# Moving the third key-projection job from the prologue into the attention loop, with the slot tables rebuilt

A Trainium2 kernel in raw Bass for eight cores, reviewed for correctness before it was run.

## The reference

~~~python
import numpy as np
import jax
import jax.numpy as jnp
def _softmax(x, axis=-1):
    return jax.nn.softmax(x, axis=axis)
def _gelu(x):
    return jax.nn.gelu(x, approximate=True)
def _silu(x):
    return jax.nn.silu(x)
def _sigmoid(x):
    return jax.nn.sigmoid(x)
def _layernorm(x, axis=-1, eps=1e-5):
    m = jnp.mean(x, axis=axis, keepdims=True)
    v = jnp.var(x, axis=axis, keepdims=True)
    return (x - m) / jnp.sqrt(v + eps)
def _scatter_add(tgt, idx, src, axis=0):
    return tgt.at[idx].add(src)
def _segment_sum(src, seg, n):
    return jax.ops.segment_sum(src, seg, n)
kernel_name = 'mk_hybrid_d1_jaxref_1024_7cc195'
def setup_inputs(seed: int = 0):
    np.random.seed(seed)
    _w = jnp.asarray
    def _L0_attn_a_setup():
        import jax, jax.numpy as jnp
        import numpy as np
        D = 1024
        def _bind(a, b):
            return jnp.fft.irfft(jnp.fft.rfft(a, axis=-1) * jnp.fft.rfft(b, axis=-1), n=a.shape[-1], axis=-1)
        def _unbind(s, q):
            return jnp.fft.irfft(jnp.fft.rfft(s, axis=-1) * jnp.conj(jnp.fft.rfft(q, axis=-1)), n=q.shape[-1], axis=-1)
        key = jax.random.key(seed)
        ks = jax.random.split(key, 7)
        scale = 1.0 / np.sqrt(D)
        x = jax.random.normal(ks[0], (4, 4096, D), dtype=jnp.float32)
        Wq = jax.random.normal(ks[1], (D, D), dtype=jnp.float32) * scale
        Wk = jax.random.normal(ks[2], (D, D), dtype=jnp.float32) * scale
        Wv = jax.random.normal(ks[3], (D, D), dtype=jnp.float32) * scale
        bq = jnp.zeros((D,), jnp.float32)
        bk = jnp.zeros((D,), jnp.float32)
        bv = jnp.zeros((D,), jnp.float32)
        return {'x': x, 'Wq': Wq, 'bq': bq, 'Wk': Wk, 'bk': bk, 'Wv': Wv, 'bv': bv}
    _L0_attn_a_in = _L0_attn_a_setup()
    def _L0_attn_b_setup():
        import jax, jax.numpy as jnp
        import numpy as np
        DIM = 1024
        HEADS = 16
        HEAD_DIM = DIM // HEADS
        THRESH = 0.29514
        SHARP = 15.0
        LN_EPS = 1e-05
        NORM_EPS = 1e-12
        def _l2norm(t):
            n = jnp.sqrt(jnp.sum(t * t, axis=-1, keepdims=True))
            return t / jnp.maximum(n, NORM_EPS)
        key = jax.random.key(seed)
        ks = jax.random.split(key, 8)
        s = 1.0 / np.sqrt(DIM)
        sg = 1.0 / np.sqrt(HEAD_DIM)
        return {'x': jax.random.normal(ks[0], (2, 2048, DIM), dtype=jnp.float32), 'Wq': jax.random.uniform(ks[1], (DIM, DIM), jnp.float32, -s, s), 'Wk': jax.random.uniform(ks[2], (DIM, DIM), jnp.float32, -s, s), 'Wv': jax.random.uniform(ks[3], (DIM, DIM), jnp.float32, -s, s), 'gq': jax.random.uniform(ks[4], (HEAD_DIM,), jnp.float32, -sg, sg), 'gk': jax.random.uniform(ks[5], (HEAD_DIM,), jnp.float32, -sg, sg), 'Wo': jax.random.uniform(ks[6], (DIM, DIM), jnp.float32, -s, s), 'bo': jax.random.uniform(ks[7], (DIM,), jnp.float32, -s, s), 'ln_w': jnp.ones((DIM,), jnp.float32), 'ln_b': jnp.zeros((DIM,), jnp.float32)}
    _L0_attn_b_in = _L0_attn_b_setup()
    def _L0_ffn_setup():
        import jax, jax.numpy as jnp
        import numpy as np
        TOP_K = 2
        key = jax.random.key(seed)
        k1, k2, k3, k4 = jax.random.split(key, 4)
        B_, S, D = (4, 8192, 1024)
        E, R = (8, 16)
        x = jax.random.normal(k1, (B_, S, D), dtype=jnp.float32)
        Wg = jax.random.normal(k2, (D, E), dtype=jnp.float32) * 0.02
        A = jax.random.normal(k3, (E, D, R), dtype=jnp.float32) * 0.02
        Bm = jax.random.normal(k4, (E, R, D), dtype=jnp.float32) * 0.02
        return {'x': x, 'Wg': Wg, 'A': A, 'B': Bm}
    _L0_ffn_in = _L0_ffn_setup()
    _d = {
        "L0_attn_a_x": _L0_attn_a_in["x"],
        "L0_attn_a_Wq": _L0_attn_a_in["Wq"],
        "L0_attn_a_bq": _L0_attn_a_in["bq"],
        "L0_attn_a_Wk": _L0_attn_a_in["Wk"],
        "L0_attn_a_bk": _L0_attn_a_in["bk"],
        "L0_attn_a_Wv": _L0_attn_a_in["Wv"],
        "L0_attn_a_bv": _L0_attn_a_in["bv"],
        "L0_attn_b_Wq": _L0_attn_b_in["Wq"],
        "L0_attn_b_Wk": _L0_attn_b_in["Wk"],
        "L0_attn_b_Wv": _L0_attn_b_in["Wv"],
        "L0_attn_b_gq": _L0_attn_b_in["gq"],
        "L0_attn_b_gk": _L0_attn_b_in["gk"],
        "L0_attn_b_Wo": _L0_attn_b_in["Wo"],
        "L0_attn_b_bo": _L0_attn_b_in["bo"],
        "L0_attn_b_ln_w": _L0_attn_b_in["ln_w"],
        "L0_attn_b_ln_b": _L0_attn_b_in["ln_b"],
        "L0_ffn_Wg": _L0_ffn_in["Wg"],
        "L0_ffn_A": _L0_ffn_in["A"],
        "L0_ffn_B": _L0_ffn_in["B"],
    }
    _x0 = _d["L0_attn_a_x"]
    _d["L0_attn_a_x"] = jax.random.normal(jax.random.fold_in(jax.random.key(seed), 1), (8, 2048, 1024), dtype=_x0.dtype)
    del _x0
    return _d
def reference(L0_attn_a_x, L0_attn_a_Wq, L0_attn_a_bq, L0_attn_a_Wk, L0_attn_a_bk, L0_attn_a_Wv, L0_attn_a_bv, L0_attn_b_Wq, L0_attn_b_Wk, L0_attn_b_Wv, L0_attn_b_gq, L0_attn_b_gk, L0_attn_b_Wo, L0_attn_b_bo, L0_attn_b_ln_w, L0_attn_b_ln_b, L0_ffn_Wg, L0_ffn_A, L0_ffn_B):
    def _L0_attn_a_ref(x, Wq, bq, Wk, bk, Wv, bv):
        import jax, jax.numpy as jnp
        import numpy as np
        D = 1024
        def _bind(a, b):
            return jnp.fft.irfft(jnp.fft.rfft(a, axis=-1) * jnp.fft.rfft(b, axis=-1), n=a.shape[-1], axis=-1)
        def _unbind(s, q):
            return jnp.fft.irfft(jnp.fft.rfft(s, axis=-1) * jnp.conj(jnp.fft.rfft(q, axis=-1)), n=q.shape[-1], axis=-1)
        q = jnp.einsum('bsd,de->bse', x, Wq) + bq
        k = jnp.einsum('bsd,de->bse', x, Wk) + bk
        v = jnp.einsum('bsd,de->bse', x, Wv) + bv
        x_k = _bind(k, v)
        s = jnp.sum(x_k, axis=1, keepdims=True)
        out = _unbind(s, q)
        return out
    def _L0_attn_b_ref(x, Wq, Wk, Wv, gq, gk, Wo, bo, ln_w, ln_b):
        import jax, jax.numpy as jnp
        import numpy as np
        DIM = 1024
        HEADS = 16
        HEAD_DIM = DIM // HEADS
        THRESH = 0.29514
        SHARP = 15.0
        LN_EPS = 1e-05
        NORM_EPS = 1e-12
        def _l2norm(t):
            n = jnp.sqrt(jnp.sum(t * t, axis=-1, keepdims=True))
            return t / jnp.maximum(n, NORM_EPS)
        B, T, D = x.shape
        mu = jnp.mean(x, axis=-1, keepdims=True)
        var = jnp.mean((x - mu) ** 2, axis=-1, keepdims=True)
        x_norm = (x - mu) / jnp.sqrt(var + LN_EPS) * ln_w + ln_b
        def split_heads(t):
            return t.reshape(B, T, HEADS, HEAD_DIM).transpose(0, 2, 1, 3)
        q = _l2norm(split_heads(x_norm @ Wq))
        k = _l2norm(split_heads(x_norm @ Wk))
        v = split_heads(x @ Wv)
        align = jnp.einsum('bhtd,bhsd->bhts', q, k)
        resonance = jax.nn.sigmoid((align - THRESH) * SHARP)
        gate_q = jnp.einsum('bhtd,d->bht', q, gq)
        gate_k = jnp.einsum('bhsd,d->bhs', k, gk)
        modulation = resonance * gate_q[..., :, None] * gate_k[..., None, :]
        collapse = jnp.einsum('bhts,bhsd->bhtd', modulation, v)
        collapse = collapse.transpose(0, 2, 1, 3).reshape(B, T, D)
        return collapse @ Wo + bo
    def _L0_ffn_ref(x, Wg, A, B):
        import jax, jax.numpy as jnp
        import numpy as np
        TOP_K = 2
        D = x.shape[-1]
        E = Wg.shape[-1]
        xs = x.reshape(-1, D)
        gate_logits = xs @ Wg
        topw, sel = jax.lax.top_k(gate_logits, TOP_K)
        topw = jax.nn.softmax(topw.astype(jnp.float32), axis=-1).astype(x.dtype)
        cw = jnp.sum(jax.nn.one_hot(sel, E, dtype=x.dtype) * topw[..., None], axis=1)
        h = jnp.einsum('td,edr->ter', xs, A)
        hw = h * cw[..., None]
        out = jnp.einsum('ter,erd->td', hw, B)
        return out.reshape(x.shape)
    x = L0_attn_a_x
    x = x + _L0_attn_a_ref(_layernorm(x, axis=-1), L0_attn_a_Wq, L0_attn_a_bq, L0_attn_a_Wk, L0_attn_a_bk, L0_attn_a_Wv, L0_attn_a_bv)
    x = x + _L0_ffn_ref(_layernorm(x, axis=-1), L0_ffn_Wg, L0_ffn_A, L0_ffn_B)
    x = x + _L0_attn_b_ref(_layernorm(x, axis=-1), L0_attn_b_Wq, L0_attn_b_Wk, L0_attn_b_Wv, L0_attn_b_gq, L0_attn_b_gk, L0_attn_b_Wo, L0_attn_b_bo, L0_attn_b_ln_w, L0_attn_b_ln_b)
    x = x + _L0_ffn_ref(_layernorm(x, axis=-1), L0_ffn_Wg, L0_ffn_A, L0_ffn_B)
    return x
~~~

## The kernel before

This version passed the check below.

Parts that the change does not touch are left out, as marked.

~~~python
from collections import namedtuple
import numpy as np
import concourse.bass as bass
import concourse.mybir as mybir
from concourse.bass_utils import run_bass_kernel_spmd
from concourse.ap import AP
F32 = mybir.dt.float32
BF16 = mybir.dt.bfloat16
AF = mybir.ActivationFunctionType
ALU = mybir.AluOpType
AX = mybir.AxisListType
D = 1024
DC = 8
H = 16
HP = 8
HD = 64
NE = 8
NR = 16
T = 2048
TC = 16
THRESH = 0.29514
SHARP = 15.0
EPS = 1e-5
AWN = NE * NR + NE
XS = 5
def Sems(nc, stage, names):
    return namedtuple(stage, names)(*[nc.alloc_semaphore(f"{stage}_{n}")
                                      for n in names.split()])
def build_core():
    nc = bass.Bass("TRN2", target_bir_lowering=False)
    dram = {"x": nc.dram_tensor("x", [T, D], F32, kind="ExternalInput")}
    for nm, shp in [("aWq", [D, D]), ("aWk", [D, D]), ("aWv", [D, D]),
# ... lines 33 to 37 left out
        dram[nm] = nc.dram_tensor(nm, shp, F32, kind="ExternalInput")
    dy = nc.dram_tensor("y", [T, D], F32, kind="ExternalOutput")
    dskew = nc.dram_tensor("skew", [128 * 2177], BF16, kind="Internal")
    ds3 = nc.dram_tensor("s3", [3 * D], BF16, kind="Internal")
    drn = nc.dram_tensor("rn", [24 * 4096], F32, kind="Internal")
    dxb1 = nc.dram_tensor("xb1", [T, D], F32, kind="Internal")
    def xrows(dt_, tc):
        return dt_.ap()[128 * tc:128 * (tc + 1), :]
    ones_row = nc.alloc_sbuf_tensor([1, 512], BF16)
    ones_col = nc.alloc_sbuf_tensor([128, 1], BF16)
    ident = nc.alloc_sbuf_tensor([128, 128], BF16)
    identf = nc.alloc_sbuf_tensor([128, 128], F32)
    lnwc = nc.alloc_sbuf_tensor([128, DC], F32)
    lnbc = nc.alloc_sbuf_tensor([128, DC], F32)
    lnbh = nc.alloc_sbuf_tensor([128, DC], BF16)
    qkb = nc.alloc_sbuf_tensor([128, 2 * DC], F32)
    mhalf = nc.alloc_sbuf_tensor([128, 1], F32)
    mvB = nc.alloc_sbuf_tensor([128, 2 * TC], F32)
    mvC = nc.alloc_sbuf_tensor([128, 2 * TC], F32)
    mvD = nc.alloc_sbuf_tensor([128, 2 * TC], F32)
    veps = nc.alloc_sbuf_tensor([128, TC], F32)
    rsB = nc.alloc_sbuf_tensor([128, TC], F32)
    nmB = nc.alloc_sbuf_tensor([128, TC], F32)
    rsD = nc.alloc_sbuf_tensor([128, TC], F32)
    nmD = nc.alloc_sbuf_tensor([128, TC], F32)
    w2C = nc.alloc_sbuf_tensor([128, 2 * TC], F32)
    r2C = nc.alloc_sbuf_tensor([128, 2 * TC], F32)
    nmC = nc.alloc_sbuf_tensor([128, TC], F32)
    swC = nc.alloc_sbuf_tensor([128, TC], F32)
    cfac = nc.alloc_sbuf_tensor([128, TC], F32)
    m8 = nc.alloc_sbuf_tensor([128, 2 * 8], F32)
    nsum = nc.alloc_sbuf_tensor([128, 2], F32)
    sg8 = nc.alloc_sbuf_tensor([128, 2 * 8], F32)
    cw8 = nc.alloc_sbuf_tensor([128, 2 * 8], F32)
    AW = nc.alloc_sbuf_tensor([128, DC * AWN], BF16)
    B_all = nc.alloc_sbuf_tensor([128, D], BF16)
    gq2 = nc.alloc_sbuf_tensor([128, 2], BF16)
    E2C = nc.alloc_sbuf_tensor([128, 2], F32)
    E2b = nc.alloc_sbuf_tensor([128, 2], BF16)
    rr = nc.alloc_sbuf_tensor([128, 2 * 32], F32)
    graw = nc.alloc_sbuf_tensor([128, 2 * 32], F32)
    gat = nc.alloc_sbuf_tensor([128, 32], F32)
    rT = nc.alloc_sbuf_tensor([32, 2 * 128], F32)
    gk2 = nc.alloc_sbuf_tensor([128, 2], BF16)
    gcol = nc.alloc_sbuf_tensor([128, 2], F32)
    usumb = nc.alloc_sbuf_tensor([128, DC], BF16)
    bqcol = nc.alloc_sbuf_tensor([128, DC], BF16)
    ntok = nc.alloc_sbuf_tensor([1, 1], BF16)
    st6 = nc.alloc_sbuf_tensor([128, 2 * 12], F32)
    scf1 = nc.alloc_sbuf_tensor([128, 1024], F32)
    scb1 = nc.alloc_sbuf_tensor([128, 1024], BF16)
    xt = nc.alloc_sbuf_tensor([128, XS * 1024], F32)
    brow = nc.alloc_sbuf_tensor([1, D], BF16)
    Wb0 = nc.alloc_sbuf_tensor([128, DC * 1024], BF16)
    fmA = nc.alloc_sbuf_tensor([128, DC * T], BF16)
    act2 = nc.alloc_sbuf_tensor([128, TC * 1024], BF16)
    Wb1 = nc.alloc_sbuf_tensor([128, DC * 1024], BF16)
    act1 = nc.alloc_sbuf_tensor([128, TC * 1024], BF16)
    act3 = nc.alloc_sbuf_tensor([128, TC * 1024], BF16)
    colT = act2
    RB = AP(xt.ap().tensor, 0, [[XS * 1024, 128], [1, 2048]]).bitcast(BF16)
    Rb = xt[:, 2048:5120]
    wst = AP(act3.ap().tensor, 8192, [[TC * 1024, 128], [1, 4096]]).bitcast(F32)
    xnb = AP(scf1.ap().tensor, 0, [[1024, 128], [1, 1024]]).bitcast(BF16)
    wub = act3[:, 12288:14336]
    Qcirc = act3[:, 14336:16384]
    open_ = []
    def salloc(shape, dt_):
        g_ = nc.sbuf_tensor(shape, dt_)
        open_.append(g_)
        handle = g_.__enter__()
        return handle
    def sfree_all():
        while open_:
            open_.pop().__exit__(None, None, None)
    srow = salloc([1, D], BF16)
    bkrow = salloc([1, D], BF16)
    plrow = salloc([1, D], BF16)
    gch = salloc([128, 1024], BF16)
    rdb = salloc([128, 1024], BF16)
    sfree_all()
    xab = salloc([128, 2 * 1024], BF16)
    xaT = salloc([128, 2 * 1024], BF16)
    hwb = salloc([128, 2 * 128], BF16)
    hwT = salloc([128, 2 * 128], BF16)
    sfree_all()
    sqb = salloc([128, 8 * 512], BF16)
    bvb = scf1
    scf2 = AP(scb1.ap().tensor, 0, [[1024, 128], [1, 1024]]).bitcast(F32)
    ured = scf2[:, 0:DC * TC]
    usum = scf2[:, DC * TC:DC * TC + DC]
    bqcrow = scb1[0:1, 0:D]
    def wrow(m):
        return AP(Wb0.ap().tensor, 2048 * m, [[DC * 1024, 128], [1, 2048]]).bitcast(F32)
    bo_all = wrow(0)
    pA = nc.alloc_psum_tensor([128, 1024], F32)
    pB = nc.alloc_psum_tensor([128, 1024], F32)
    pP1 = nc.alloc_psum_tensor([128, 1024], F32)
    pP2 = nc.alloc_psum_tensor([128, 1024], F32)
    pAb = AP(pA.ap().tensor, 0, [[1024, 128], [1, 1024]]).bitcast(BF16)
    pBb = AP(pB.ap().tensor, 0, [[1024, 128], [1, 1024]]).bitcast(BF16)
    pTb = AP(pP2.ap().tensor, 0, [[1024, 128], [1, 1024]]).bitcast(BF16)
    pEb = AP(pP1.ap().tensor, 0, [[1024, 128], [1, 1024]]).bitcast(BF16)
    pH = pP2[:, 512:512 + AWN]
    pW = pTb[:, 1536:1664]
    pCol = pP2[:, 896:896 + DC]
    def psab(i):
        return pA if i % 2 == 0 else pB
    def score_ps(i):
        return (pA, pB, pP1)[i % 3]
    pS = pP2[:, 0:512]
    pF = pP2[:, 512:1024]
    SROW = ((pA, 0), (pB, 0), (pP1, 0), (pP2, 0), (pA, 0), (pA, 512), (pB, 0), (pB, 512))
    def s_psum(r):
        ps, o = SROW[r]
        return ps[:, o:o + 1024 - 128 * r]
    def s_row(r):
        return act2[:, 1024 * r + 128 * r:1024 * (r + 1)]
    def s_left(r):
        return AP(act2.ap().tensor, 1024 * (r + 1) + 128 * r,
                  [[TC * 1024, 128], [1024, 7 - r], [1, 128]])
    def l_psum(r):
        o = 1024 * (r % 2)
        return pEb[:, o:o + 128 * (7 - r)]
    def prow(j):
        return act2[:, 8192 + 1024 * j:8192 + 1024 * (j + 1)]
    def wq_psum(g):
        o = 1024 * (g % 2)
        return (pAb if g % 4 < 2 else pBb)[:, o:o + 1024]
    def rotated(ic, nn):
        a = (512 * nn - 128 * ic) % 1024
        w = min(512, 1024 - a)
        return ((0, a, w),) if w == 512 else ((0, a, w), (w, 0, 512 - w))
    def block_at(b):
        if b < 16:
            hp, q = b // 2, b % 2
        else:
            hp, q = b % HP, 2 + (b - 16) // HP
        return hp, T * hp + 512 * q
    JOBS = [jb for hp in range(HP) for jb in (("K", hp), ("A", hp))]
    JOBS += [("B", hp) for hp in range(HP)]
    NJ = len(JOBS)
    CHUNKS = [(j, c) for j in range(NJ) for c in range(4 if JOBS[j][0] == "K" else 2)]
    NCH = len(CHUNKS)
    END = [sum(4 if kind == "K" else 2 for kind, _ in JOBS[:j + 1]) for j in range(NJ)]
    PRE = END[JOBS.index(("K", 2))]
    JPRE = 4
    ROW0 = 9
    ROWC = [CHUNKS.index((JOBS.index(("A", hp)), c)) for c in range(2)
            for hp in range(4, HP)]
    INS = [n for n in range(PRE, NCH) if n not in ROWC]
    def job_tiles(j):
        return 16 if JOBS[j][0] == "K" else 8
    def job_ended(n):
        return [j for j in range(JPRE, NJ) if END[j] == n]
    def chunk_dst(n):
        j, c = CHUNKS[n]
        kind, hp = JOBS[j]
        o = T * hp + 512 * c + (1024 if kind == "B" else 0)
        return (act3 if kind == "K" else act2)[:, o:o + 512]
    def chunk_bias(n):
        kind, hp = JOBS[CHUNKS[n][0]]
        return qkb[:, hp:hp + 1] if kind == "K" else qkb[:, DC + hp:DC + hp + 1]
    def chunk_sq(n):
        return sqb[:, 512 * (n % 8):512 * (n % 8) + 512]
    def chunk_ps(n):
        if n >= PRE:
            return pF
        return psab(n // 2)[:, 512 * (n % 2):512 * (n % 2) + 512]
    def chunk_rb(n):
        j, c = CHUNKS[n]
        o = 512 * c + (0 if JOBS[j][0] == "K" else 2048)
        return Rb[:, o:o + 512]
    CHUNK_AT, SQ_AT, GATE_AT, TURN_AT = {}, {JPRE: 1}, {JPRE: 2}, {2: 0, 3: 0}
    slot = 3
    for n_ in INS:
        j_, c_ = CHUNKS[n_]
        CHUNK_AT[n_] = slot
        slot += 2
        if 10 <= j_ <= 2 * HP:
            sums = j_ - 2 + c_ if c_ < 2 else 0
        else:
            sums = j_ - 1 if c_ == 0 and j_ > JPRE + 1 else 0
        if sums:
            SQ_AT[sums], GATE_AT[sums], TURN_AT[sums - 1] = slot, slot + 1, slot + 1
            slot += 2 if sums < 8 else 3
    SQ_AT[NJ - 1], GATE_AT[NJ - 1], TURN_AT[NJ - 2] = slot + 1, slot + 2, slot + 2
    TURN_AT[NJ - 1] = slot + 5
    SCALE_AT = {n_: TURN_AT[j_] + 7 + c_ + (4 if j_ == 3 else 0)
                for n_, (j_, c_) in enumerate(CHUNKS) if j_ >= 2}
    def turn_ps(j):
        o = 256 if j == 3 else 128
        return pF[0:32, o:o + 128]
    def before(at, p):
        return sum(q < p for q in at.values())
    SCALED = {0: 2, 4: 3, 8: 4, 12: 5, 16: 6}
    SCALED.update({2 * TC * hp: END[JOBS.index(("A", hp))] for hp in range(1, HP)})
    SCALED.update({TC * (2 * HP + hp): END[JOBS.index(("B", hp))] for hp in range(HP)})
    KIN = 12
    P0 = 141
    def d_tp(k):
        return pTb[:, 1024:2048] if k < KIN else pEb[:, 0:1024]
    def d_h(k):
        return (pP2 if k < KIN else pP1)[:, 512:512 + AWN]
    def d_hs(k):
        return half(scf2, k, 256)[:, 0:AWN] if k < KIN else d_h(k)
    def d_w(k):
        return (pTb if k < KIN else pEb)[:, 1536:1664]
    su = Sems(nc, "setup", "v id pool g gq0 gq1 gk0 gk1")
    wl = Sems(nc, "wload", "aWk aWv aWq abk abv bvb abq bWv bWo bbo")
    wf = Sems(nc, "wfold", "lw lb bb ld0 ld1 fold copy mm acc")
    fw = Sems(nc, "ffnw", "wg wa wb")
    lnA = Sems(nc, "lnA", "ld0 ld1 ld2 ld3 ld4 st rt app mm ev us")
    sg = Sems(nc, "gramS", "row left ea ev")
    gp = Sems(nc, "gramP", "mm ev lmm lev")
    gh = Sems(nc, "gramH", "mm ea ev wr")
    sk = Sems(nc, "skew", "rd mm ea ev s3 circ")
    wq = Sems(nc, "wqT", "mm ea ev")
    mp = Sems(nc, "mproj", "mm ev bmm bev")
    lnA_ld = (lnA.ld0, lnA.ld1, lnA.ld2, lnA.ld3, lnA.ld4)
    ao = Sems(nc, "aout", "mm ev ld0 ld1 ld2 ld3 ld4")
    FFSEM = "st rt app tp xe hm gd gs hw tw we om oe"
    ffB = Sems(nc, "ffB", FFSEM + " st0 st1 st2 st3 st4")
    lnC = Sems(nc, "lnC", "st rt app mm ev")
    bv = Sems(nc, "bv", "mm ev")
    pr = Sems(nc, "prep", "rj re pj sq ce sp ss sg cl gr rt tr te wr rk rq nm vs")
    at = Sems(nc, "att", "al sg av g0 g1 ev")
    wo = Sems(nc, "wo", "mm bo ev")
    ffD = Sems(nc, "ffD", FFSEM + " he ld0 ld1 ld2 ld3 ld4 st0 st1 st2 st3 st4")
    ao_ld = (ao.ld0, ao.ld1, ao.ld2, ao.ld3, ao.ld4)
    ffB_st = (ffB.st0, ffB.st1, ffB.st2, ffB.st3, ffB.st4)
    ffD_ld = (ffD.ld0, ffD.ld1, ffD.ld2, ffD.ld3, ffD.ld4)
    ffD_st = (ffD.st0, ffD.st1, ffD.st2, ffD.st3, ffD.st4)
    at_g = (at.g0, at.g1)
    def xrow(k):
        return xt[:, 1024 * (k % XS):1024 * (k % XS) + 1024]
    def xdslot(k):
        return k % 4 if k < TC - 1 else 4
    def xdrow(k):
        m = xdslot(k)
        return xrow(2 + m) if m < 3 else wrow(m - 2)
    def gqs(b):
        return scf1[:, 512 * (b % 2):512 * (b % 2) + 512]
    def half(buf, k, n=1024):
        return buf[:, n * (k % 2):n * (k % 2) + n]
    def pool_prog(g):
        n = 0
        def fence(instr):
            nonlocal n
            n += 1
            instr.then_inc(su.g, 1)
            g.wait_ge(su.g, n)
        ordered = 0
        def in_order(instr):
            nonlocal ordered
            ordered += 1
            instr.then_inc(su.pool, 1)
            g.wait_ge(su.pool, ordered)
        def wload(dst, name, sem):
            g.dma_start(
                out=dst[:, 0:DC * 1024].rearrange("p (ch e) -> p ch e", ch=DC),
                in_=AP(dram[name], 0,
                       [[1024, 128], [128 * 1024, DC], [1, 1024]])).then_inc(sem, 16)
        def bload(name, sem, row=brow):
            g.dma_start(out=row[0:1, 0:D],
                        in_=dram[name].ap()[None, :]).then_inc(sem, 16)
        def norm_root(st, rt, mv, rs_, nm_, k):
            g.wait_ge(st, k + 1)
            in_order(g.tensor_scalar(veps[:, k:k + 1], mv[:, 2 * k + 1:2 * k + 2], EPS,
                                     None, ALU.add))
            in_order(g.tensor_tensor(rs_[:, k:k + 1], veps[:, k:k + 1], mhalf[:],
                                     ALU.pow))
            g.tensor_scalar(nm_[:, k:k + 1], mv[:, 2 * k:2 * k + 1], -1.0,
                            rs_[:, k:k + 1], ALU.mult, ALU.mult).then_inc(rt, 1)
        bload("abv", wl.abv)
        bload("abk", wl.abk, bkrow)
        g.dma_start(out=bvb[:], in_=AP(dram["abv"], 0, [[0, 128], [1, D]])
                    ).then_inc(wl.bvb, 16)
        fence(g.memset(ident[:], 0.0))
        fence(g.memset(mhalf[:], -0.5))
        g.affine_select(out=ident[:], in_=ident[:],
                        compare_op=ALU.not_equal, fill=1.0, base=0,
                        pattern=[[-1, 128]], channel_multiplier=1).then_inc(su.id, 1)
        for k in range(TC):
            norm_root(lnA.st, lnA.rt, mvB, rsB, nmB, k)
            if k == 10:
                wload(Wb0, "aWv", wl.aWv)
            elif k == 13:
                wload(Wb1, "aWk", wl.aWk)
        wload(act3, "aWq", wl.aWq)
        g.dma_start(out=bqcol[:], in_=AP(dram["abq"], 0, [[1, 128], [128, DC]]),
                    allow_slow_non_contiguous=True).then_inc(wl.abq, 16)
        g.wait_ge(lnA.us, 1)
        s0, s1 = scf2[:, 256:384], scf2[:, 384:512]
        s2 = s0
        fence(g.iota(s0[:, 0:2], pattern=[[-64, 2]], base=0,
# ... lines 334 to 406 left out
        def job_root(j):
# ... lines 408 to 410 left out
            root = g.tensor_tensor(v_, v_, AP(mhalf.ap().tensor, 0, [[1, 128], [0, m]]),
                                   ALU.pow)
            if JOBS[j][0] == "K":
                root.then_inc(pr.rt, 1)
            else:
                in_order(root)
        def job_gate(j):
# ... lines 418 to 420 left out
            root = AP(rr.ap().tensor, 32 * (j % 2), [[64, 128], [1, m], [m, 2]])
            if JOBS[j][0] == "K":
                g.wait_ge(pr.rt, j + 1)
                if j >= 2:
# ... lines 425 to 438 left out
        def square(n):
            if n in ROWC:
                g.wait_ge(pr.re, len(ROWC))
            else:
                g.wait_ge(pr.ce, INS.index(n) + 1)
            g.wait_ge(pr.ss, CHUNKS[n - 8][0] + 1)
            g.tensor_tensor(chunk_sq(n), chunk_dst(n), chunk_dst(n), ALU.mult
                            ).then_inc(pr.sp, 1)
        def bo_add(k):
            g.wait_ge(ffD_ld[xdslot(k)], 16 * (k // 4 + 1) if k < TC - 1 else 16)
            g.tensor_tensor(xdrow(k), xdrow(k), bo_all, ALU.add).then_inc(wo.bo, 1)
        for hp in range(JPRE // 2):
            job_root(2 * hp)
            job_gate(2 * hp)
# ... lines 453 to 455 left out
        for p in range(P0):
            for n in INS:
                if CHUNK_AT[n] + 1 == p:
                    square(n)
                    if n + 1 in ROWC:
                        square(n + 1)
                        square(n + 2)
                    if n + 1 == END[JOBS.index(("K", HP - 1))]:
                        g.wait_ge(pr.pj, PRE + INS.index(n) + 1)
                        wload(Wb1, "bWo", wl.bWo)
            for j in range(JPRE, NJ):
                if SQ_AT[j] == p:
                    job_root(j)
                if GATE_AT[j] == p:
                    job_gate(j)
                    if JOBS[j][0] == "A":
                        v_scale(JOBS[j][1])
        g.wait_ge(wl.bbo, 16)
        bo_add(0)
# ... lines 475 to 484 left out
    SETUP_G = 11
    def sync_prog(y):
# ... lines 487 to 541 left out
        def spread(j):
            key, w = JOBS[j][0] == "K", 128 * job_tiles(j)
            y.wait_ge(pr.te, j + 1)
            y.dma_start(out=AP(drn, 4096 * j, [[128, 32], [1, 128]]),
                        in_=half(rT, j, 128)).then_inc(pr.wr, 16)
            y.wait_ge(pr.wr, 16 * (j + 1))
            if j >= 2:
                prev = j - 2 if j < 2 * HP else j - 1
                y.wait_ge(pr.nm, max(END[prev], 6))
            o = 0 if key else 2048
            for a in range(2):
# ... lines 553 to 573 left out
        for p in range(16 * TC):
            for j in range(2, NJ):
                if TURN_AT[j] == p:
                    spread(j)
            if p % 8 == 1 and 9 <= p < 8 * 31:
                load_gate(p // 8 + 1)
            if p == SCALE_AT[END[2 * HP - 2] - 1] + 1:
                y.wait_ge(pr.nm, END[2 * HP - 2])
                load_x1(0)
                load_x1(1)
            if p == CHUNK_AT[NCH - 1] + 2:
                y.wait_ge(pr.pj, PRE + len(INS))
                y.dma_start(out=bo_all, in_=AP(dram["bbo"], 0, [[0, 128], [1, D]])
                            ).then_inc(wl.bbo, 16)
# ... lines 588 to 592 left out
            for k in range(KIN):
                if p == P0 + 8 * k + 24:
                    store_y(k)
                if p == P0 + 8 * k + 26 and k + 4 < TC - 1:
                    load_x1(k + 4)
        for k in range(KIN, TC):
# ... lines 599 to 603 left out
    def tensor_prog(t):
# ... lines 605 to 727 left out
        for j in range(DC):
            t.wait_ge(gp.ev, j + 1)
            for ic in range(DC):
                for nn in range(2):
                    for c, a, w in rotated(ic, nn):
                        t.matmul(pP1[:, 512 * nn + c:512 * nn + c + w],
                                 Wb1[:, 1024 * j + 128 * ic:1024 * j + 128 * (ic + 1)],
                                 prow(j)[:, a:a + w],
                                 start=(j == 0 and ic == 0), stop=False)
        t.wait_ge(wl.abk, 16)
        t.wait_ge(gp.lev, 1)
        for ic in range(DC):
            for nn in range(2):
                for c, a, w in rotated(ic, nn):
                    mm = t.matmul(pP1[:, 512 * nn + c:512 * nn + c + w],
                                  bkrow[0:1, 128 * ic:128 * (ic + 1)],
                                  plrow[0:1, a:a + w], start=False,
                                  stop=(ic == DC - 1 and c + w == 512))
        mm.then_inc(gh.mm, 1)
        t.wait_ge(wl.aWq, 16)
# ... lines 748 to 819 left out
        def chunk(n, part=range(DC)):
            kind, hp = JOBS[CHUNKS[n][0]]
            W_ = Wb1 if kind == "K" else Wb0
            if part[0] == 0:
# ... lines 824 to 826 left out
                elif n == 2:
                    t.wait_ge(bv.ev, 2 * TC)
                    t.wait_ge(lnC.ev, TC)
                    t.wait_ge(pr.re, len(ROWC))
                elif n >= PRE:
                    bank_free(CHUNK_AT[n])
                elif 4 <= n < PRE:
                    t.wait_ge(pr.sq, n - 3)
            c = CHUNKS[n][1] + (2 if kind == "B" else 0)
            for dc in part:
                mm = (t.matmul if n < PRE else by_columns)(
                    chunk_ps(n), W_[:, 1024 * dc + 128 * hp:1024 * dc + 128 * (hp + 1)],
                    fmA[:, T * dc + 512 * c:T * dc + 512 * (c + 1)],
                    start=(dc == 0), stop=(dc == DC - 1))
            if part[-1] == DC - 1:
                mm.then_inc(pr.pj, 1)
        def row_chunk(m, part):
            hp, c = JOBS[CHUNKS[ROWC[m]][0]][1], CHUNKS[ROWC[m]][1]
            if part[0] == 0:
                t.wait_ge(wf.fold, 8)
                t.wait_ge(lnC.ev, 4 * (c + 1))
                if m >= 1:
                    t.wait_ge(pr.re, m)
            for dc in part:
                mm = t.matmul(pB[:, 512:1024],
                              Wb0[:, 1024 * dc + 128 * hp:1024 * dc + 128 * (hp + 1)],
                              fmA[:, T * dc + 512 * c:T * dc + 512 * (c + 1)],
                              start=(dc == 0), stop=(dc == DC - 1))
            if part[-1] == DC - 1:
                mm.then_inc(pr.rj, 1)
        def bank_free(p):
            t.wait_ge(pr.ce, sum(q + 1 < p for q in CHUNK_AT.values()))
            t.wait_ge(pr.cl, JPRE + before(SQ_AT, p))
            t.wait_ge(pr.gr, JPRE + before(GATE_AT, p))
            if p > 0:
                t.wait_ge(pr.te, 2 + before(TURN_AT, p))
        def job_sq(j):
            if END[j] <= PRE:
                t.wait_ge(pr.sq, END[j])
            else:
                t.wait_ge(pr.sp, END[j] - PRE)
            n0 = END[j] - job_tiles(j) // 4
            for tc in range(job_tiles(j)):
                n = n0 + tc // 4
                tok = slice(128 * (tc % 4), 128 * (tc % 4) + 128)
                mm = t.matmul(pF[:, 2 * tc:2 * tc + 2], chunk_sq(n)[:, tok],
                              E2b[:, 0:2], start=True, stop=True)
            mm.then_inc(pr.ss, 1)
        def job_gate(j):
            gsel = gk2 if JOBS[j][0] == "K" else gq2
            n0 = END[j] - job_tiles(j) // 4
            for tc in range(job_tiles(j)):
                n = n0 + tc // 4
                tok = slice(128 * (tc % 4), 128 * (tc % 4) + 128)
                mm = t.matmul(pF[:, 32 + 2 * tc:32 + 2 * tc + 2],
                              chunk_dst(n)[:, tok], gsel[:, 0:2], start=True, stop=True)
            mm.then_inc(pr.sg, 1)
        def job_turn(j):
            t.wait_ge(pr.rt, j + 1)
            t.matmul(turn_ps(j), half(rr, j, 32), identf[:], start=True, stop=True
                     ).then_inc(pr.tr, 1)
        t.wait_ge(fw.wg, 16)
        t.wait_ge(fw.wa, 16 * DC)
        t.wait_ge(fw.wb, 16)
        t.wait_ge(wl.bWv, 16)
        t.wait_ge(wf.bb, 1)
        for it in range(TC + 3):
            if it < TC:
                aout(it)
            if 1 <= it <= TC:
                if it >= 3:
                    t.wait_ge(lnC.ev, it - 2)
                norm_tp(ffB.app, it - 1, xab, ffB.tp, pTb)
            if it >= 3:
                v_proj(it - 3, 0)
            if 1 <= it <= TC:
                if it >= 2:
                    t.wait_ge(wf.acc, it - 1)
                ffn_h(ffB, it - 1, pH)
            if it == TC + 1:
                chunk(0)
                chunk(1)
            if 2 <= it <= TC + 1:
                t.wait_ge(ffB.xe, min(it, TC))
                norm_tp(lnC.app, it - 2, xnb, lnC.mm, pTb)
            if it >= 3:
                v_proj(it - 3, 1)
            if ROW0 <= it <= TC:
                row_chunk(it - ROW0, range(0, 4))
            if 1 <= it <= TC:
                ffn_tw(ffB, it - 1, pW)
                if ROW0 <= it:
                    row_chunk(it - ROW0, range(4, 8))
                bias_cols(it - 1)
                ffn_o(ffB, it - 1)
        chunk(2)
        chunk(3)
        chunk(4)
        t.wait_ge(su.g, SETUP_G)
        t.wait_ge(ffB.we, TC)
        t.wait_ge(wf.acc, 2 * DC)
        job_sq(0)
        job_gate(0)
        chunk(5)
        chunk(6)
        t.wait_ge(pr.cl, 1)
        t.wait_ge(pr.gr, 1)
        job_sq(1)
        job_gate(1)
        chunk(7)
        chunk(8)
        t.wait_ge(pr.cl, 2)
        t.wait_ge(pr.gr, 2)
        job_turn(0)
        chunk(9)
        t.wait_ge(pr.te, 1)
        job_turn(1)
        chunk(10)
        t.wait_ge(pr.te, 2)
        job_sq(2)
        job_gate(2)
        chunk(11)
        chunk(12)
        t.wait_ge(pr.cl, 3)
        t.wait_ge(pr.gr, 3)
        job_sq(3)
        job_gate(3)
        for n in range(13, PRE):
            chunk(n)
        def kq_pair(p):
            if p == 0:
                bank_free(0)
                job_turn(2)
                job_turn(3)
            for n in INS:
                if CHUNK_AT[n] == p:
                    chunk(n, range(0, 4))
                elif CHUNK_AT[n] + 1 == p:
                    chunk(n, range(4, 8))
            for j in range(JPRE, NJ):
                if SQ_AT[j] == p:
                    bank_free(p)
                    job_sq(j)
                if GATE_AT[j] == p:
                    bank_free(p)
                    job_gate(j)
                if TURN_AT[j] == p:
                    bank_free(p)
                    job_turn(j)
        def scores(i):
            b, sc = i // TC, i % TC
            hp, q0 = block_at(b)
            ps = score_ps(i)
            if i in SCALED:
                t.wait_ge(pr.nm, SCALED[i])
            if i >= 3:
                t.wait_ge(at.sg, i - 2)
            for a in range(2):
                mm = t.matmul(ps[:, 512 * a:512 * (a + 1)],
                              act3[64 * a:64 * a + 64,
                                   T * hp + 128 * sc:T * hp + 128 * (sc + 1)],
                              act2[64 * a:64 * a + 64, q0:q0 + 512],
                              start=True, stop=True)
            mm.then_inc(at.al, 1)
        def key_sums(i):
            b, sc = i // TC, i % TC
            hp, _ = block_at(b)
            t.wait_ge(at.sg, i + 1)
            if sc == 0 and b >= 1:
                t.wait_ge(at.ev, b)
            if sc == 0 and b % 2 == 0 and b < 2 * HP:
                t.wait_ge(pr.vs, hp + 1)
            for a in range(2):
                mm = t.matmul(pS[64 * a:64 * a + 64, :],
                              act1[:, 1024 * sc + 128 * hp + 64 * a:
                                   1024 * sc + 128 * hp + 64 * (a + 1)],
                              RB[:, 1024 * (i % 4) + 512 * a:
                                 1024 * (i % 4) + 512 * (a + 1)],
                              start=(sc == 0), stop=(sc == TC - 1))
            mm.then_inc(at.av, 1)
        def wo_mm(f, j, ps):
            tc, nn = f // 2, f % 2
            return (by_columns if tc < KIN else t.matmul)(
                ps, colT[:, T * j + 128 * tc:T * j + 128 * (tc + 1)],
                Wb1[:, 1024 * j + 512 * nn:1024 * j + 512 * (nn + 1)],
                start=(j == 0), stop=(j == HP - 1))
        def ff_pair(w, r):
            if r in (0, 1, 3, 4) and w < KIN:
                f = 2 * w + r // 3
                if r == 0:
                    t.wait_ge(wo.ev, f)
                    if w == 0:
                        bank_free(P0)
                        t.wait_ge(wl.bWo, 16)
                        t.wait_ge(at.ev, 16)
                    if w == 8:
                        t.wait_ge(at.ev, 24)
                    if w >= 2:
                        t.wait_ge(ffD.he, w - 1)
                    if w >= 3:
                        t.wait_ge(ffD.oe, 2 * (w - 2))
                if r == 3:
                    t.wait_ge(wo.ev, f)
                    t.wait_ge(ffD.xe, w)
                for j in range(4 * (r % 3), 4 * (r % 3) + 4):
                    mm = wo_mm(f, j, pF)
                if r % 3 == 1:
                    mm.then_inc(wo.mm, 1)
            if r == 2 and 1 <= w <= KIN:
                if w < KIN:
                    t.wait_ge(wo.ev, 2 * w + 1)
                else:
                    t.wait_ge(ffD.oe, 2 * (w - 2))
                norm_tp(ffD.app, w - 1, xab, ffD.tp, d_tp(w - 1))
            if r == 5:
                if w < KIN:
                    t.wait_ge(wo.ev, 2 * w + 2)
                if w == KIN + 1:
                    t.wait_ge(ffD.oe, 2 * (w - 2))
                if 1 <= w <= KIN:
                    t.wait_ge(ffD.xe, w)
                    for dc in range(DC):
                        mm = ffn_h_mm(w - 1, d_h(w - 1), dc, by_columns)
                    mm.then_inc(ffD.hm, 1)
                if w >= 2:
                    ffn_tw(ffD, w - 2, d_w(w - 2))
            if r == 6 and w >= 2:
                t.wait_ge(ffD.we, w - 1)
                t.wait_ge(ffD.he, min(w, KIN))
                ffn_o_mm(w - 2, pF, 0, by_columns).then_inc(ffD.om, 1)
            if r == 7 and w >= 2:
                t.wait_ge(ffD.oe, 2 * (w - 2) + 1)
                ffn_o_mm(w - 2, pF, 1, by_columns).then_inc(ffD.om, 1)
        t.wait_ge(ffB.oe, TC)
        t.wait_ge(pr.sq, PRE)
        scores(0)
        for p in range(16 * TC):
            scores(2 * p + 1)
            if 2 * p + 2 < 32 * TC:
# ... lines 1066 to 1114 left out
    def vector_prog(v):
# ... lines 1116 to 1217 left out
        def job_clamp(j):
            m = job_tiles(j)
            v.wait_ge(pr.ss, j + 1)
            if j < JPRE:
                v.wait_ge(pr.sg, j + 1)
            if j >= 2:
                v.wait_ge(pr.tr, j - 1)
                if JOBS[j][0] == "K":
                    v.wait_ge(pr.vs, j // 2)
            v.tensor_scalar(AP(rr.ap().tensor, 32 * (j % 2), [[64, 128], [1, m], [m, 2]]),
                            pF[:, 0:2 * m].rearrange("p (t a) -> p t a", a=2),
                            1e-24, None, ALU.max).then_inc(pr.cl, 1)
        def job_gate(j):
            v.wait_ge(pr.sg, j + 1)
            if j > JPRE:
                v.wait_ge(pr.tr, j)
            elif j >= 2:
# ... lines 1235 to 1242 left out
        def chunk_scale(n):
            j = CHUNKS[n][0]
            if JOBS[j][0] == "K":
                v.wait_ge(pr.rk, 32 * (j // 2 + 1))
            else:
# ... lines 1248 to 1250 left out
        def kq_pair(p):
            for n in INS:
                if CHUNK_AT[n] + 1 == p:
                    v.wait_ge(pr.pj, PRE + INS.index(n) + 1)
                    v.tensor_scalar(chunk_dst(n), pF, chunk_bias(n), None, ALU.add
                                    ).then_inc(pr.ce, 1)
            for j in range(JPRE, NJ):
                if SQ_AT[j] == p:
                    job_clamp(j)
                if GATE_AT[j] == p:
                    job_gate(j)
            for j in range(2, NJ):
                if TURN_AT[j] == p:
                    job_evict(j)
            for n in range(END[1], NCH):
                if SCALE_AT[n] == p:
                    chunk_scale(n)
# ... lines 1268 to 1320 left out
        def ff_pair(w, r):
            if r == 0 and 2 <= w:
                gate_apply(ffD, w - 2, d_hs(w - 2))
            if r == 1 and w < KIN:
                wo_add(2 * w)
                d_stats(w, 0)
            if r == 2 and 1 <= w <= KIN:
                d_tp_copy(w - 1)
            if r == 4 and w < KIN:
                wo_add(2 * w + 1)
                d_stats(w, 1)
            if r == 5:
# ... lines 1333 to 1336 left out
                if 1 <= w <= KIN:
                    v.drain()
                    gate_top(ffD, w - 1, d_hs(w - 1))
            if r == 6 and w >= 2:
                d_add(w - 2, 0)
            if r == 7:
# ... lines 1343 to 1346 left out
        for p in range(16 * TC):
            if p % 8 == 0 and p >= 8:
                gated_sums(p // 8 - 1)
            kq_pair(p)
# ... lines 1351 to 1378 left out
    def scalar_prog(s):
# ... lines 1380 to 1437 left out
        for it in range(TC + 3):
# ... lines 1439 to 1460 left out
            if ROW0 <= it <= TC:
                m = it - ROW0
                hp = JOBS[CHUNKS[ROWC[m]][0]][1]
                s.wait_ge(wf.acc, DC)
                s.wait_ge(pr.rj, m + 1)
                s.activation(chunk_dst(ROWC[m]), pB[:, 512:1024], AF.Identity,
                             bias=qkb[:, DC + hp:DC + hp + 1]).then_inc(pr.re, 1)
        s.wait_ge(wf.acc, 2 * DC)
        for n in range(PRE):
            s.wait_ge(pr.pj, n + 1)
            if n >= 8:
# ... lines 1472 to 1514 left out
_IN_MAP = [
# ... lines 1516 to 1524 left out
def kernel(**inputs):
    B = inputs["L0_attn_a_x"].shape[0]
# ... lines 1527 to 1539 left out
~~~

## The change

The change shortens the work that precedes the attention loop. The four chunks of job ("K", 2) leave the PSUM prologue and become ordinary in-loop chunks through `pF`, so `PRE` drops from 16 to 12 and the loop's slot counter starts at 1. The squares, gate and turn of job 4 are now scheduled by the same table builder as the later jobs. Tighter spacing (`slot += 2 if sums < 15 else 3`) absorbs the extra slots, so that the last turn still falls before `P0 = 141`.

~~~diff
--- before.py
+++ after.py
@@ -179,9 +179,9 @@
     NJ = len(JOBS)
     CHUNKS = [(j, c) for j in range(NJ) for c in range(4 if JOBS[j][0] == "K" else 2)]
     NCH = len(CHUNKS)
     END = [sum(4 if kind == "K" else 2 for kind, _ in JOBS[:j + 1]) for j in range(NJ)]
-    PRE = END[JOBS.index(("K", 2))]
+    PRE = END[JOBS.index(("A", 1))]
     JPRE = 4
     ROW0 = 9
     ROWC = [CHUNKS.index((JOBS.index(("A", hp)), c)) for c in range(2)
             for hp in range(4, HP)]
@@ -207,21 +207,23 @@
     def chunk_rb(n):
         j, c = CHUNKS[n]
         o = 512 * c + (0 if JOBS[j][0] == "K" else 2048)
         return Rb[:, o:o + 512]
-    CHUNK_AT, SQ_AT, GATE_AT, TURN_AT = {}, {JPRE: 1}, {JPRE: 2}, {2: 0, 3: 0}
-    slot = 3
+    CHUNK_AT, SQ_AT, GATE_AT, TURN_AT = {}, {}, {}, {2: 0, 3: 0}
+    slot = 1
     for n_ in INS:
         j_, c_ = CHUNKS[n_]
         CHUNK_AT[n_] = slot
         slot += 2
         if 10 <= j_ <= 2 * HP:
             sums = j_ - 2 + c_ if c_ < 2 else 0
         else:
-            sums = j_ - 1 if c_ == 0 and j_ > JPRE + 1 else 0
+            sums = j_ - 1 if c_ == 0 and j_ > JPRE else 0
         if sums:
-            SQ_AT[sums], GATE_AT[sums], TURN_AT[sums - 1] = slot, slot + 1, slot + 1
-            slot += 2 if sums < 8 else 3
+            SQ_AT[sums], GATE_AT[sums] = slot, slot + 1
+            if sums > JPRE:
+                TURN_AT[sums - 1] = slot + 1
+            slot += 2 if sums < 15 else 3
     SQ_AT[NJ - 1], GATE_AT[NJ - 1], TURN_AT[NJ - 2] = slot + 1, slot + 2, slot + 2
     TURN_AT[NJ - 1] = slot + 5
     SCALE_AT = {n_: TURN_AT[j_] + 7 + c_ + (4 if j_ == 3 else 0)
                 for n_, (j_, c_) in enumerate(CHUNKS) if j_ >= 2}
@@ -945,15 +947,12 @@
         t.wait_ge(pr.te, 2)
         job_sq(2)
         job_gate(2)
         chunk(11)
-        chunk(12)
         t.wait_ge(pr.cl, 3)
         t.wait_ge(pr.gr, 3)
         job_sq(3)
         job_gate(3)
-        for n in range(13, PRE):
-            chunk(n)
         def kq_pair(p):
             if p == 0:
                 bank_free(0)
                 job_turn(2)
~~~

## The check

The check is the build for the chip, then a run in the instruction-level simulator with its race detector on. The run must end, and the outputs must be finite and agree with the reference within bounds. The ways it can end:

A. it passes
B. a data race: two accesses to the same memory (SBUF, PSUM or DRAM) that nothing orders, a PSUM bank conflict among them
C. a semaphore race: a wait that different increments can meet, or an increment or clear that is not ordered with a wait and can change what the wait sees
D. deadlock or hang: instructions wait on each other for ever, whether the build finds the cycle, the simulator stops, or the run times out
E. NaN or inf turns up in an output or on the way
F. wrong values: finite, but they differ from the reference by more than the check allows
G. a read of memory that was never written or still holds another tile's data, or an access out of bounds
H. the build refuses the kernel: no space, an operand or instruction that the hardware rules do not allow, or a check of the builder such as low-precision accumulation
I. the chip stops the program with an error

## The review, before the run

**Tables after the change.** `END` is 4, 6, 10, 12, 16, 18, 22, 24, 28, 30, and so on. `INS` grows from 40 to 44 entries.
- Chunks 12 to 15 start at slots 1, 3, 5, 7. Chunk 16 is at 9, 17 at 13, 18 at 15, 19 to 21 at 19, 21, 23, 22 at 25, 23 at 29 and 24 at 31.
- `SQ_AT[4]`=11, `GATE_AT[4]`=12, `TURN_AT[4]`=18, `TURN_AT[5]`=28, `TURN_AT[6]`=34, `TURN_AT[7]`=44.
- At the end, `TURN_AT[22]`=137 and `TURN_AT[23]`=140. This is below `P0`, so `bank_free(P0)` and Pool's `range(P0)` still cover everything.

**Prologue.** Chunks 0 to 11 are exactly the chunks of jobs 0 to 3. `job_sq(3)` takes the `pr.sq` branch because `END[3]`=12 is not above `PRE`. `t.wait_ge(pr.sq, PRE)` before `scores(0)` still covers `pA` and `pB`. Safe.

**`sqb` ring.** `square(12)` waits for `pr.ss` 2 (chunk 4 belongs to job 1) and `square(20)` waits for 5, supplied by `job_sq(4)` at slot 11. `job_sq(4)` needs `pr.sp` of 16−12=4, which the squares at slots 2, 4, 6 and 8 supply. Safe.

**`pF` bank.** The chunk at slot 1 calls `bank_free(1)`, which asks for `pr.te` 4. Vector evicts turns 2 and 3 at slot 0. Chunk, square, gate and turn uses of the bank remain separated by `ce`, `cl`, `gr` and `te`. Safe.

**`rr` and `Rb` reuse.** `job_clamp(4)` waits for `pr.tr` 3, and `spread(4)` waits for `pr.nm` 10. `SCALE_AT` still increases with n, so the meaning of an `nm` count is unchanged. Safe.

**Deadlines of `pr.nm` (least trust).** Tensor waits `t.wait_ge(pr.nm, SCALED[i])`, where `SCALED` maps `2 * TC * hp` to `END` of job A hp. Scores 32·hp are issued in tensor iteration p = 16·hp − 1. Vector must therefore complete the scaling in a slot that it can reach without tensor passing that iteration.

`SCALE_AT` is `TURN_AT[j]+7+c`, plus 4 for j=3:

| hp | scores i | tensor p | needs nm | last scale slot before | after |
|---|---|---|---|---|---|
| 1 | 32 | 15 | 12 | 12 | 12 |
| 2 | 64 | 31 | 18 | 28 | 36 |
| 3 | 96 | 47 | 24 | 44 | 52 |
| 4 | 128 | 63 | 30 | 58 | 64 |
| 5 | 160 | 79 | 36 | 72 | 76 |

The old table kept three slots of margin at hp 2 and 3. The new table misses by five at both, and by one at hp 4. Tighter spacing recovers the slots only from `sums` 8 onward, which is too late for these heads.

**Can vector run ahead to slot 36?** It cannot.
- By the end of vector slot 31 the scaled chunks are 0 to 11 and 12 to 15 (slots 25 to 28), so `nm` is 16.
- Tensor stands at `scores(64)` in p=31, waiting for 18.
- At p=32 vector runs `gated_sums(3)`. Behind it stands `kq_pair(32)`, where chunk 24 (`CHUNK_AT` 31) requires `v.wait_ge(pr.pj, PRE + INS.index(n) + 1)` = 12+12+1 = 25.
- `pj` is 24. The 25th increment comes from the second half of chunk 24, which tensor issues in its own `kq_pair(32)`, after `scores(64)`.
- Slot 33 would also need `pr.ss` 8 from tensor's p=33.

Chunks 16 and 17 are scaled only at vector slots 35 and 36. Tensor waits on vector and vector waits on tensor. No other engine is seen to raise `nm`: Pool and scalar do not scale in-loop chunks, and sync only waits on it. Engine queues execute in order, so vector cannot take slot 36 early.

**Numerics, shapes, memory.** The in-loop path already served other K jobs with the same bias, destination and bank. K2's destination in `act3` is columns 4096 to 6143, with weights and layout unchanged. No new unwritten read appears before the stall, and nothing is misordered before p=31.

Chances: A 3%, B 2%, C 1%, D 91%, E 0.5%, F 1%, G 0.5%, H 0.5%, I 0.5%.

Forecast: D

## The result

The version produced NaN or inf.

~~~text
NonfiniteError: rn has 32768 nan elements, 100%
~~~

## The repair

A later version passed the same check. Against the failing version:

~~~diff
--- before.py
+++ after.py
@@ -214,24 +214,27 @@
         j_, c_ = CHUNKS[n_]
         CHUNK_AT[n_] = slot
         slot += 2
         if 10 <= j_ <= 2 * HP:
             sums = j_ - 2 + c_ if c_ < 2 else 0
         else:
             sums = j_ - 1 if c_ == 0 and j_ > JPRE else 0
         if sums:
             SQ_AT[sums], GATE_AT[sums] = slot, slot + 1
-            if sums > JPRE:
+            if sums > JPRE and sums - 1 not in TURN_AT:
                 TURN_AT[sums - 1] = slot + 1
-            slot += 2 if sums < 15 else 3
+            slot += 2
+        if (j_ in (6, 8) and c_ == 1) or (j_ in (10, 12, 14) and c_ == 3):
+            TURN_AT[j_ - 1] = slot
+            slot += 1
     SQ_AT[NJ - 1], GATE_AT[NJ - 1], TURN_AT[NJ - 2] = slot + 1, slot + 2, slot + 2
     TURN_AT[NJ - 1] = slot + 5
-    SCALE_AT = {n_: TURN_AT[j_] + 7 + c_ + (4 if j_ == 3 else 0)
+    SCALE_AT = {n_: TURN_AT[j_] + 6 + c_ + (4 if j_ == 3 else 0)
                 for n_, (j_, c_) in enumerate(CHUNKS) if j_ >= 2}
     def turn_ps(j):
         o = 256 if j == 3 else 128
         return pF[0:32, o:o + 128]
     def before(at, p):
         return sum(q < p for q in at.values())
     SCALED = {0: 2, 4: 3, 8: 4, 12: 5, 16: 6}
     SCALED.update({2 * TC * hp: END[JOBS.index(("A", hp))] for hp in range(1, HP)})
     SCALED.update({TC * (2 * HP + hp): END[JOBS.index(("B", hp))] for hp in range(HP)})
~~~

## Why

**The fault.** The rebuilt slot table moves the turn of job 5 behind a reader whose place is fixed. In `sync_prog`, trip p first runs `spread(j)` for a j with `TURN_AT[j] == p`. It then runs `if p % 8 == 1 and 9 <= p < 8 * 31:` with `load_gate(p // 8 + 1)`. `spread(j)` writes job j's 4096 elements of `drn` (the tensor `rn`). The gate loads do not move with `TURN_AT`.

**Trips.** Blocks 2·hp and 2·hp+1 use head pair hp (`block_at`), so their gates belong to job ("A", hp), which is job 2·hp+1. `load_gate(2*hp)` is issued at p = 16·hp − 7.

| hp | load_gate at p | turn before | turn failing | turn repaired |
|---|---|---|---|---|
| 2 | 25 | 20 | 28 | 21 |
| 3 | 41 | 36 | 44 | 38 |
| 4 | 57 | 50 | 56 | 55 |
| 5 | 73 | 64 | 68 | 68 |

In the failing version chunks 12 to 15 take slots 1 to 7. `TURN_AT[5]` is set only with `sums` = 6, after chunk 22 at slot 25, and so becomes 28. On sync's own queue `load_gate(4)` at p=25 therefore stands before `spread(5)` at p=28. Job 5's part of `rn` has not been written and holds the simulator's NaN.

**The message.** The body of `load_gate` is left out. `gqs(b)` is 128 × 512, and one half, 64 partitions × 512 tokens, is 32768 elements. A read wholly inside an unwritten region gives "100%". The printed use of `drn`, in `spread`, waits on `pr.wr` after its own write, so it should not find its row unwritten.

**A second fault from the same shift (not run).** The scales of chunks 16 and 17 move to vector slots 35 and 36. Tensor's `scores(64)`, in trip 31, waits for `pr.nm` 18. Before those slots, at slot 32, vector has a wait for `pr.pj` 25, which the second half of chunk 24 raises in tensor's `kq_pair(32)`, later in tensor's order. By these lines, and if tensor calls `kq_pair(p)` in trip p as vector does (tensor's call is left out), the program would stop there. The NaN read lies on sync's path to `spread(5)`, which those scales need, so it comes first.

**The repair.**
- `TURN_AT[j_ - 1] = slot` for `j_ in (6, 8)` at c=1 and `(10, 12, 14)` at c=3 gives the turns of jobs 5, 7, 9, 11 and 13 their own slots: 21, 38, 55, 68, 81. The entries for jobs 5 and 7 put the write of the row before the gate load again at hp 2 and 3. The order in sync's queue is restored, not hidden.
- `sums - 1 not in TURN_AT` is needed with it. Without it the older assignment would move job 5 back to slot 29.
- `TURN_AT[j_] + 6 + c_` has no part in the NaN. It serves the `pr.nm` deadline. At hp 4 the last scale falls at 62, against 63 with `+ 7`, and tensor reaches `scores(128)` in trip 63. At hp 2 and 3 the earlier turns alone meet the deadline; with `+ 6` the last scales are at 28 and 45.
- `slot += 2` without the 3 pays for the five added slots. The last turn falls at 137, below `P0 = 141`. It has nothing to do with the NaN.

**Not settled.** The evidence does not show `load_gate`'s own waits, or whether the deadlock would appear with only the gate order mended.

## On a chip

The misorder is in sync's program, so a chip would also load block 4's gates before job 5's row is written. It would take whatever that DRAM held, with no checker to object, and by the printed waits it would then probably hang at the `pr.nm` wait of `scores(64)`. This rests on the code; nothing shown says what fresh DRAM holds, and no chip run is shown.

## The review in hindsight

The review computed `TURN_AT[5]`=28 and saw that late turns miss fixed deadlines, which is the root of the failure. Its table of deadlines followed one consumer of the turn, the scaling counted by `pr.nm`, and so it chose D.

The step that went wrong is "No new unwritten read appears before the stall, and nothing is misordered before p=31." The remark "sync only waits on it" speaks of who raises `nm` and agrees with the printed lines. What was left unchecked is whether anything on sync's queue needs a turn's result at a fixed trip.

The printed loop has such a reader: `if p % 8 == 1 and 9 <= p < 8 * 31:` calls `load_gate(p // 8 + 1)`, so block 4 loads at p=25, three trips before `spread(5)` at 28. The body of `load_gate` is left out. Its name, its fixed period, the 512-column `gqs(b)` and the 16 of 32 turned rows that an A job's roots leave free were enough to put it in the deadline table next to `pr.nm`.

The `pr.nm` cycle it derived holds by the printed lines, and the repair meets that deadline too. It lies later in the run, and the recorded run stopped before it could show.

## What to carry to other kernels

When a slot table is rebuilt, list every consumer of each table entry on every engine. Include those that run at fixed trips such as `p % 8 == 1`, and compare producer and consumer slots for each head. If both are issued from one queue, compare their program order: a producer moved behind its consumer leaves the consumer reading memory not yet written. The right program order alone does not order a DMA's read after an earlier DMA's write; the consumer's DMA must also wait for the producer's completion, as `spread` does with `pr.wr`. After finding one missed deadline, look for an earlier one before naming how the run ends.
